# A change to a kernel

A Trainium2 kernel in raw Bass. Each change is traced through the code before it is run; then its result is given, and at the end why.

## The inputs

From the reference program:

~~~python
kernel_name = 'mk_flamingo_gated_d1_seqx_r4_7e499d'
~~~

The reference program's inputs, by name, type and shape:

~~~text
x: float32 [16, 128, 512]
ctx_2048: float32 [16, 128, 512]
g_xattn: float32 [1]
g_ffn: float32 [1]
L0_xattn_gamma: float32 []
L0_ffn_down_w: float32 [512, 256]
L0_ffn_down_b: float32 [256]
L0_ffn_up_w: float32 [256, 512]
L0_ffn_up_b: float32 [512]
L0_ffn_router_w: float32 [512, 8]
L0_ffn_router_b: float32 [8]
L0_ffn_shared_w1: float32 [256, 256]
L0_ffn_shared_b1: float32 [256]
L0_ffn_shared_w2: float32 [256, 256]
L0_ffn_shared_b2: float32 [256]
L0_ffn_core_w: float32 [512, 512]
L0_ffn_core_b: float32 [512]
L0_ffn_e0_w1: float32 [256, 256]
L0_ffn_e0_b1: float32 [256]
L0_ffn_e0_w2: float32 [256, 256]
L0_ffn_e0_b2: float32 [256]
L0_ffn_e1_w1: float32 [256, 512]
L0_ffn_e1_b1: float32 [512]
L0_ffn_e1_w2: float32 [512, 256]
L0_ffn_e1_b2: float32 [256]
L0_ffn_e2_w1: float32 [256, 768]
L0_ffn_e2_b1: float32 [768]
L0_ffn_e2_w2: float32 [768, 256]
L0_ffn_e2_b2: float32 [256]
L0_ffn_e3_w1: float32 [256, 1024]
L0_ffn_e3_b1: float32 [1024]
L0_ffn_e3_w2: float32 [1024, 256]
L0_ffn_e3_b2: float32 [256]
L0_ffn_e4_w1: float32 [256, 256]
L0_ffn_e4_b1: float32 [256]
L0_ffn_e4_w2: float32 [256, 256]
L0_ffn_e4_b2: float32 [256]
L0_ffn_e5_w1: float32 [256, 512]
L0_ffn_e5_b1: float32 [512]
L0_ffn_e5_w2: float32 [512, 256]
L0_ffn_e5_b2: float32 [256]
L0_ffn_e6_w1: float32 [256, 768]
L0_ffn_e6_b1: float32 [768]
L0_ffn_e6_w2: float32 [768, 256]
L0_ffn_e6_b2: float32 [256]
L0_ffn_e7_w1: float32 [256, 1024]
L0_ffn_e7_b1: float32 [1024]
L0_ffn_e7_w2: float32 [1024, 256]
L0_ffn_e7_b2: float32 [256]
~~~

## The kernel

This version passes the check below. Parts that the changes do not touch are left out, as marked.

~~~python
from contextlib import ExitStack
import numpy as np
import concourse.bass as bass
from concourse import mybir
F32 = mybir.dt.float32
F16 = mybir.dt.float16
U32 = mybir.dt.uint32
I32 = mybir.dt.int32
ALU = mybir.AluOpType
ACT = mybir.ActivationFunctionType
AX = mybir.AxisListType
P = 128
B, D, L = 16, 128, 512
# ... lines 14 to 39 left out
G4 = 4
# ... lines 41 to 54 left out
class Tally:
    def __init__(self, sem, step=1):
        self.sem, self.step, self.value, self.at = sem, step, 0, {}
    def plan(self, *key, n=1):
        self.value += self.step * n
        self.at[key] = self.value
class Clock:
    def __init__(self, eng, period, setup, apart=False):
        self.eng, self.turn, self.period, self.setup = eng, None, period, setup
        self.apart = apart
    def wait(self, tally, *key, apart=False):
        if key not in tally.at:
            assert self.turn is None and key[0] < 0
            return
        v = tally.at[key]
        if self.turn is not None:
            later = (key[0] + self.period,) + key[1:]
            v = v + self.turn * (tally.at[later] - v)
            if apart or self.apart:
                v = self.eng.to_reg(v)
                self.eng.wait_ge(self.setup.sem, self.setup.value)
        self.eng.wait_ge(tally.sem, v)
    def index(self, n):
        return n if self.turn is None else n + self.turn * self.period
def pack(inputs):
# ... lines 80 to 87 left out
    col = lambda n: f(g(n)).reshape(-1, P).T
# ... lines 89 to 134 left out
def program(nc, x, ctx_kv, gx, gf, gamma, wall, bcol, b2, rw, rb, upb, coreb, const, ones, out):
    x1s = nc.dram_tensor("x1_rows", [B, P, L], F32, kind="Internal").ap()
    us = nc.dram_tensor("u_rows", [B, P, L], F32, kind="Internal").ap()
    sq = nc.dram_tensor("q_scratch", [B, P, PARTS, L], F16, kind="Internal").ap()
    sk = nc.dram_tensor("k_scratch", [B, P, PARTS, L], F16, kind="Internal").ap()
    sd = nc.dram_tensor("den_scratch", [B, 2, NH, L], F32, kind="Internal").ap()
    with ExitStack() as whole:
        ps = lambda n, s, c: c.enter_context(nc.psum_tensor(n, s, F32))
        sb = lambda n, s, d=F32, c=whole: c.enter_context(nc.sbuf_tensor(n, s, d))
        sem = lambda n: whole.enter_context(nc.semaphore(n))
# ... lines 145 to 152 left out
        with ExitStack() as c:
            parts_a, ends = attention(nc, c, keep, sb, ps, sem, x, ctx_kv, gx, gf, gamma, wall, const, ones, x1s, us, sq, sk, sd)
        with ExitStack() as c:
            parts_b = ffn(nc, c, keep, sb, ps, sem, ends, x1s, us, bcol, b2, rw, rb, upb, coreb, const, out)
# ... lines 157 to 168 left out
def attention(nc, c, keep, sb, ps, sem, x, ctx_kv, gx, gf, gamma, wall, const, ones, x1s, us, sq, sk, sd):
# ... lines 170 to 204 left out
    T = lambda n, step=1: Tally(sem(n), step)
    t_cst, t_gates, t_one, t_vt, t_gate = T("a_cst", 16), T("a_gates", 16), T("a_ones", 16), T("a_vt"), T("a_gate")
    t_x, t_c, t_wl = ([T(f"{n}_in{i}", 16) for i in range(2)] for n in ("x", "ctx", "w"))
    t_sq, t_sk = T("q_out", 16), T("k_out", 16)
    t_stk = [[T(f"stack_in{g}_{i}", 16) for i in range(2)] for g in range(2)]
    t_m = [T(f"max_row_in{g}", 16) for g in range(2)]
    t_ds, t_dc, t_rs, t_rb = T("den_out", 16), T("den_in", 16), T("recip_out", 16), T("recip_in", 16)
    t_st, t_xr, t_us = T("x1_out", 16), T("x_again", 16), T("u_out", 16)
    t_nat, t_ring, t_pv = T("pe_nat"), T("pe_ring"), T("pe_pv")
    t_use, t_ev = T("act_ring"), T("act_evac")
    t_max, t_dve, t_pool = T("dve_max"), T("dve_small"), T("pool")
    t_cst.plan("all")
    t_lead, t_lead_k = T("dve_lead"), T("act_lead")
    for what in ("veps", "qf", "qh", "ql"):
# ... lines 219 to 263 left out
    def pool_jobs(w):
# ... lines 265 to 274 left out
        if 2 <= w < B + 2:
            jobs += [(w - 2, "att"), (w - 2, "x1")]
        return jobs
    for w in range(-1, B + 3):
# ... lines 279 to 282 left out
        if w + 1 < B:
            for t_ in (t_x[(w + 1) % 2], t_c[(w + 1) % 2]):
                t_.plan(w + 1)
            for t_ in (t_sq, t_sk):
                t_.plan(w + 1, n=2)
# ... lines 288 to 293 left out
        if 2 <= w < B + 2:
            t_ds.plan(w - 2, n=2)
            t_rb.plan(w - 2)
            for t_ in (t_dc, t_rs, t_xr):
                t_.plan(w - 2)
# ... lines 299 to 302 left out
    def over_windows(eng, body, tail, apart=False):
        ck = Clock(eng, 2, t_cst, apart)
# ... lines 305 to 310 left out
        ck.turn = None
# ... lines 312 to 314 left out
    late = {}
    def sync(sp, tail):
# ... lines 317 to 340 left out
        def body(ck, w):
            b, t, s = w + 1, w - 2, w - 3
            if w < 0:
# ... lines 344 to 349 left out
                sp.dma_start(cst[:, :], const[:, 0:NCONST]).then_inc(t_cst.sem, 16)
# ... lines 351 to 366 left out
            if t >= 0:
                ck.wait(t_pool, t - 1, "x1")
# ... lines 369 to 376 left out
            elif b < B:
                for side in (1, 0):
                    scr, hl, high, t_, last = ((sq, qhl, 0, t_sq, "ql"), (sk, khl, 1, t_sk, "kl"))[side]
# ... lines 380 to 383 left out
                    sp.dma_start(scr[ck.index(b), :, 0:2], hl[b % 2][:, :, :]).then_inc(t_.sem, 16)
                    sp.dma_start(scr[ck.index(b), :, 2], hl[b % 2][:, high, :]).then_inc(t_.sem, 16)
# ... lines 386 to 388 left out
            if t >= 0:
                ck.wait(t_rs, t)
                ck.wait(t_pool, t - 1, "att")
# ... lines 392 to 421 left out
        late["sync"] = last_x1, last_u
        over_windows(sp, body, tail, apart=True)
    def tensor(pe, tail):
        pe.wait_ge(t_cst.sem, 16)
# ... lines 426 to 559 left out
    def vector(dve, tail):
# ... lines 561 to 571 left out
        def small(ck, b, what):
# ... lines 573 to 579 left out
            elif what == "xstats":
                ck.wait(t_pool, b, "x1")
# ... lines 582 to 590 left out
        def body(ck, w):
# ... lines 592 to 602 left out
            for job in todo:
                tail.get(job, lambda: None)()
                small(ck, *job)
        def last_stats():
            for what in ("xstats", "xaggr"):
                small(Clock(dve, 2, t_cst), B - 1, what)
        late["vector"] = last_stats
        over_windows(dve, body, tail)
    def gpsimd(pool, tail):
        pool.memset(minus_half[:, :], -0.5).then_inc(t_vt.sem, 1)
        def job(ck, b, what):
# ... lines 614 to 616 left out
            if what == "na":
                ck.wait(t_ev, b, 1)
                ck.wait(t_pool, b - 1, "att")
# ... lines 620 to 626 left out
            elif what == "att":
# ... lines 628 to 630 left out
            elif what == "x1":
                ck.wait(t_xr, b)
                ck.wait(t_pool, b, "att")
# ... lines 634 to 664 left out
                done(pool.tensor_scalar(v[:, 3:4], v[:, 2:3], SCALE, None, ALU.mult))
            elif what == "qf":
                ck.wait(t_pool, b, "rs")
                if b == 1:
                    pool.wait_ge(t_lead.sem, t_lead.at["ql",])
                done(pool.tensor_scalar(qf[:, :], xt[i], v[:, 0:1], v[:, 3:4], ALU.add, ALU.mult))
            elif what == "qh":
                ck.wait(t_pool, b, "qf")
                ck.wait(t_sq, b - 2)
                done(pool.tensor_scalar(qhl[i][:, 0, :], qf[:, :], 1.0, 1.0, ALU.mult, ALU.mult))
            elif what == "ql":
                ck.wait(t_pool, b, "qh")
                done(pool.tensor_tensor(qhl[i][:, 1, :], qf[:, :], qhl[i][:, 0, :], ALU.subtract))
            elif what == "kh":
                ck.wait(t_c[b % 2], b)
                ck.wait(t_sk, b - 2)
                done(pool.tensor_scalar(khl[i][:, 1, :], ct[i], 1.0, 1.0, ALU.mult, ALU.mult))
            elif what == "kl":
                if b == 0:
                    pool.wait_ge(t_lead_k.sem, t_lead_k.at["kh",])
                else:
                    ck.wait(t_pool, b, "kh")
                done(pool.tensor_tensor(khl[i][:, 0, :], ct[i], khl[i][:, 1, :], ALU.subtract))
            elif what == "whi":
                ck.wait(t_wl[i], b)
                done(pool.tensor_copy(whi[:, bass.ds(ck.index(b) * WCH, WCH)], wst[i]))
            elif what == "wlo":
                ck.wait(t_pool, b, "whi")
                cols = bass.ds(ck.index(b) * WCH, WCH)
                done(pool.tensor_tensor(wlo[:, cols], wst[i], whi[:, cols], ALU.subtract))
# ... lines 695 to 701 stand in the diff
                pool.memset(keep["zs"][:, :], 0.0).then_inc(t_vt.sem, 1)
                pool.wait_ge(t_cst.sem, 16)
                pool.wait_ge(t_gate.sem, 1)
                pool.tensor_tensor(gate[:, 5:6], gate[:, 3:4], gate[:, 2:3], ALU.mult).then_inc(t_gate.sem, 1)
                pool.wait_ge(t_gate.sem, 2)
                pool.tensor_scalar(cme[:, 0:2], cst[:, K_ME:K_ME + 2], gate[:, 5:6], None, ALU.mult).then_inc(t_gate.sem, 1)
                pool.wait_ge(t_gate.sem, 3)
# ... lines 709 to 715 stand in the diff
    def free_scores(eng):
        eng.wait_ge(t_ring.sem, t_ring.at[B - 1, "st", 7, 3])
    def free_early(eng):
        eng.wait_ge(t_ring.sem, t_ring.at[B - 2, "st", 7, 3])
        eng.wait_ge(t_pv.sem, t_pv.at[B - 2, 7])
        eng.wait_ge(t_sq.sem, t_sq.value)
        eng.wait_ge(t_sk.sem, t_sk.value)
    def free_products(eng):
        eng.wait_ge(t_pv.sem, t_pv.value)
        eng.wait_ge(t_use.sem, t_use.value)
        eng.wait_ge(t_ev.sem, t_ev.value)
    def free_hosts(eng):
        eng.wait_ge(t_pool.sem, t_pool.at[B - 2, "wlo"])
        eng.wait_ge(t_ring.sem, t_ring.at[B - 1, "vt", 1])
    def free_weights(eng):
        eng.wait_ge(t_pool.sem, t_pool.at[B - 1, "wlo"])
    def free_last(eng):
        eng.wait_ge(t_st.sem, t_st.value)
        eng.wait_ge(t_us.sem, t_us.value)
    def free_sums(eng):
        eng.wait_ge(t_pool.sem, t_pool.at[B - 1, "nb"])
        eng.wait_ge(t_ds.sem, t_ds.value)
    def free_merged(eng):
        eng.wait_ge(t_pool.sem, t_pool.at[B - 1, "att"])
    def stored(eng, b):
        eng.wait_ge(t_st.sem, t_st.at[b,])
        eng.wait_ge(t_us.sem, t_us.at[b,])
    def scores_read(eng):
        eng.wait_ge(t_max.sem, t_max.value)
    return ({"sync": sync, "tensor": tensor, "scalar": scalar, "vector": vector, "gpsimd": gpsimd},
            {"stacks": free_stacks, "early": free_early, "products": free_products, "hosts": free_hosts, "weights": free_weights, "sums": free_sums, "merged": free_merged, "last": free_last,
             "stored": stored, "scores": scores_read, "scores_done": free_scores, "late": late})
def ffn(nc, c, keep, sb, ps, sem, ends, x1s, us, bcol, b2, rw, rb, upb, coreb, const, out):
# ... lines 749 to 778 left out
    gcur, to = A("gcur", [P, 4, 2]), A("to", [P, 2, 2], U32)
# ... lines 780 to 783 left out
    row_of = lambda r, i: rows[i] if i < 2 or r else firsts[i - 2]
# ... lines 785 to 788 left out
    XB = A("XB", [P, G4, L])
    ysb = [A(f"ysb{i}", [P, 2, LAT]) for i in range(2)]
    acc = A("acc", [P, B, LAT])
    quarter = lambda r: acc[:, G4 * r:G4 * r + G4, :].rearrange("p t c -> p (t c)").bitcast(F16)
    rows += [quarter(3)[:, i * ROW:(i + 1) * ROW] for i in range(2)]
    firsts = [XB[:, :, :].rearrange("p t c -> p (t c)").bitcast(F16)[:, i * ROW:(i + 1) * ROW] for i in range(2)]
    sa = [y[:, :, :].rearrange("p a c -> p (a c)") for y in ysb]
    xb, ub = [X, XB, X, XB], [XA, XA, u, XA]
    flat = lambda v: v[:, :, :].rearrange("p a c -> p (a c)")
    gT = [flat(XA).bitcast(F16)[:, i * 1024:(i + 1) * 1024].rearrange("p (k q) -> p k q", k=4) for i in range(4)]
    uv = flat(u).bitcast(F16)
    ah, al = ([uv[:, (2 * k + i) * 1024:(2 * k + i + 1) * 1024].rearrange("p (n q) -> p n q", n=4) for i in range(2)] for k in range(2))
    af = [flat(X)[:, i * 1024:(i + 1) * 1024].rearrange("p (n q) -> p n q", n=4) for i in range(2)]
    zrow = zs[:, :]
    lane = lambda n: acc[:, 2 * (n % 8):2 * (n % 8) + 2, :]
    blank = flat(u)[:, 0:ROW].rearrange("p (a c) -> p a c", a=2)
    xl = [uf[:, k, :] for k in range(LB)] + [gf_[:, 0, :], gf_[:, 1, :], flat(gh).bitcast(F32), flat(gl).bitcast(F32)]
    xl += [XA[:, k, :] for k in range(G4)]
    oh, ol = ([flat(v)[:, i * 1024:(i + 1) * 1024].rearrange("p (k q) -> p k q", k=2) for i in range(2)] for v in (uh, ul))
    Y = [ps(f"Y{i}", [P, G4, LAT], c) for i in range(2)]
    EH = [ps(f"EH{i}", [P, 2, L], c) for i in range(2)]
    H = [EH[i // 2][:, i % 2, :] for i in range(4)]
    N = [Y[i // 2][:, 2 * (i % 2):2 * (i % 2) + 2, :].rearrange("p t q -> p (t q)") for i in range(4)]
    RT = [Y[1][:, 2 * i:2 * i + 2, :].rearrange("p t q -> p (t q)").bitcast(F16) for i in range(2)]
    EY = [Y[1][:, 2 * i:2 * i + 2, :] for i in range(2)]
    T = lambda n, step=1: Tally(sem(n), step)
    t_in, t_xs = T("f_in", 16), T("f_xb_out", 16)
    t_xx, t_uu = ([T(f"{n}{i}", 16) for i in range(2)] for n in ("f_x", "f_u"))
    t_in.plan("all", n=5)
    t_col = T("f_column_in", 16)
    t_in2 = T("f_in2", 16)
    t_in2.plan("all", n=2)
    t_pe, t_act, t_dve, t_pool = T("f_pe"), T("f_act"), T("f_dve"), T("f_pool")
    t_sc = [T(f"scatter_out{i}", 16) for i in range(G4)]
    t_zr = T("zero_rows", 16)
    t_gt = [T(f"block_in{i}", 16) for i in range(4)]
    t_mt = [T(f"meta_in{i}", 16) for i in range(4)]
    t_ad = [T(f"y_added{i}", 16) for i in range(2)]
    t_as, t_dz = T("sums_out", 16), T("dump_zero", 16)
    t_dz.plan("all", n=B + 2)
    t_al = [T(f"sums_in{n}", 16) for n in range(8)]
    t_xl = [T(f"xb_in{i}", 16) for i in range(12)]
    t_o = T("f_out", 16)
    R_ = lambda names: [("r", n) for n in names]
    route_a = [f"max{t}" for t in range(G4)] + [f"idx{t}" for t in range(G4)] + ["ef", "m1", "m2", "ms", "cs", "ca"]
    route_p = ["psum", "prcp", "q2", "p2s", "dz"]
    route_b = ["rk", "p1", "p2", "sl", "su"]
    route_c = ["g1", "g2", "G1", "G2", "Gi", "G"]
    route_t = ["pn", "pr", "pq"]
    tables = ["nf", "nz", "ni", "nb", "H", "c1", "c2", "c3", "ex", "dx", "A", "M1", "r1", "M2", "r2", "pki", "D", "valid",
              "e", "h", "t", "f", "b", "sub", "ro0", "ro1", "ro2", "ro", "wo0", "wo", "bo0", "bo"]
    four = lambda name: [(name, k) for k in range(4)]
    def seq(engine, r):
        cur = lambda ops: [(r, *o) for o in ops if r < NG]
        old = lambda ops: [(r - 1, *o) for o in ops if r > 0]
        if r == 0:
            return [(0, *o) for o in {
                "pe": four("uT") + [("lg", 0), ("lt", 0), ("h", 0), ("h", 1), ("rk", 0)] + four("rt") + [("gt", 0)],
                "act": [("pexp", 1), ("e2", 0), ("h", 0), ("h", 1)] + four("gu") + four("guh") + four("row") + [("gt", 0)],
                "dve": four("uf") + [("lpc", 0)] + four("ul") + R_(["lred", "lb", "lmx", "lsub", "lcl"] + route_a + route_p) +
                       [("gl", 0), ("gl", 1)] + R_(route_c) + four("meta") + R_(route_b) + [("gul", 0), ("gul", 1), ("gtl", 0), ("gul", 2), ("gul", 3)],
                "pool": four("uhp") + [("gh", 0), ("gh", 1)] + four("sc"),
            }[engine]]
        last = r == NG - 1
        older = lambda ops: [(r - 2, *o) for o in ops if r > 1]
        if engine == "pe":
            ahead = cur(four("uT")) + older([("y", 1)]) + old([("a", 0), ("a", 1)]) + \
                cur([("lg", 0), ("lt", 0), ("h", 0), ("h", 1), ("rk", 0)] + ([("tot", 0)] if last else [])) + \
                (old([("y", 0)]) + cur(four("rt")) + old([("core", 0)]) if last else old([("y", 0), ("core", 0)]) + cur(four("rt"))) + \
                cur([("gt", 0)]) + old([("core", 1), ("core", 2)])
            if last:
                return ahead + old([("y", 1)]) + cur([("a", 0), ("a", 1)]) + old([("core", 3)]) + cur([("y", 0), ("y", 1)])
            return ahead + old([("core", 3)])
        if engine == "act":
            ahead = cur([(n, k) for k in range(LB) for n in ("uT", "uh")]) + old([("a", 0), ("sah", 0)]) + cur([("lg", 0)]) + \
                old([("a", 1), ("sah", 1)]) + older([("acc", 0), ("acc", 1)]) + cur([("pexp", 1), ("h", 0), ("gh", 0), ("h", 1), ("gh", 1), ("e2", 0)]) + \
                cur(four("row") + [("gt", 0)] + four("gu"))
            if last:
                return ahead + old([("acc", 0), ("acc", 1)]) + cur([("a", 0), ("sah", 0), ("a", 1), ("sah", 1)] + four("guh") + [("acc", 0), ("acc", 1)])
            return ahead + cur(four("guh"))
        if engine == "dve":
            low = lambda i: cur([("gl", i)]) if r == 1 else []
            ahead = cur(four("ul")) + old([("sal", 0)]) + cur(R_(["lred", "lb", "lmx", "lsub", "lcl"] + route_a)) + low(0) + \
                cur(R_(route_t + route_p)) + low(1) + cur(R_(route_b)) + (cur(R_(tables[:2])) if last else []) + \
                cur(R_(route_c) + four("meta")) + old([("sal", 1), ("core", 0)]) + cur([("gtl", 0)]) + old([("core", 1)]) + \
                (cur(R_(tables[2:])) if last else []) + old([("core", 2)])
            return ahead + (cur([("sal", 0), ("sal", 1)]) if last else []) + old([("core", 3)]) + cur(four("gul"))
        return cur(([("gl", 0), ("gl", 1)] if r > 1 else []) + four("sc"))
    ENGINES = (("pe", t_pe), ("act", t_act), ("dve", t_dve), ("pool", t_pool))
    BODIES = range(NG)
    for name, tally in ENGINES:
        for o in [o for r in BODIES for o in seq(name, r)]:
            if o[1] != "sc":
                tally.plan(*o)
    for r in range(NG):
        t_xx[r % 2].plan(r)
        t_uu[r % 2].plan(r)
        for t in range(G4):
            t_sc[t].plan(r, t, n=2)
        if r < NG - 1:
            t_xs.plan(r, n=G4)
    early = {(0, "uT", k): k for k in range(LB)}
    early |= {(0, "lg", 0): 0, (0, "lt", 0): 1, (0, "h", 0): 2, (0, "h", 1): 3}
    moved = {(t_act, (0, "lg", 0)): (t_dve, (0, "lpc", 0))}
    for o in [(r, *o) for r in range(NG) for o in (("sah", 0), ("sah", 1), ("pexp", 1), ("e2", 0))]:
        moved[t_pool, o] = t_act, o
    for o in [(r, "gh", k) for r in range(1, NG) for k in range(2)]:
        moved[t_pool, o] = t_act, o
    for o in [(r, "gl", k) for r in range(2, NG) for k in range(2)]:
        moved[t_dve, o] = t_pool, o
    for k in range(LB):
        moved[t_act, (0, "uT", k)] = t_dve, (0, "uf", k)
        moved[t_act, (0, "uh", k)] = t_pool, (0, "uhp", k)
    ring = []
    for o in [o for r in BODIES for o in seq("pe", r) if o not in early]:
        if o[1] in ("uT", "lg", "lt", "h", "a", "gt", "core", "rk", "tot"):
            ring.append(o)
    place = {o: n for n, o in enumerate(ring)}
    bank = lambda *o: N[early[o]] if o in early else H[place[o] % 4]
    t_ah, t_sum = T("f_high"), T("f_sum")
    for j in range(NJ):
        t_gt[j % 4].plan(j)
        t_mt[j % 4].plan(j)
        t_ad[j % 2].plan(j, n=2)
        for n in range(2):
            t_act.plan("E", j, n)
            t_dve.plan("E", j, n)
            t_ah.plan("E", j, n)
            if n == 0 and j >= 1:
                t_dve.plan("E", j - 1, "y")
    t_dve.plan("E", NJ - 1, "y")
    for j in range(NJ + 1):
# ... lines 921 to 925 left out
    t_bc, t_gc, t_to = T("f_bcur"), T("f_gcur"), T("f_to")
    for j in range(NJ):
        for t_ in (t_bc, t_gc, t_to):
            t_.plan(j)
# ... lines 930 to 945 left out
            t_act.plan("C", n, "oh")
            t_dve.plan("C", n, "ol")
        else:
            t_dve.plan("C", n, FIN)
            t_o.plan("C", n)
    token = lambda n: Y[n % 4 // 2][:, 2 * (n % 2), :].rearrange("p (k q) -> p k q", k=2)
    piece = lambda v, n: v[n // G4 % 2][:, :, n % G4 * P:(n % G4 + 1) * P]
    where = {t: (xl[n], n) for n, t in enumerate(C_ORDER[4:])}
    for n, t in enumerate(C_ORDER[4:]):
        t_xl[n].plan(t)
    def summands(n):
        one, two = (lane(n)[:, k, :] for k in range(2))
        return one, one, two
    t_z, t_zd, t_zp = T("f_z"), T("f_zd"), T("f_zp")
    def wait(eng, tally, *key):
        tally, key = moved.get((tally, key), (tally, key))
        if key in tally.at:
            eng.wait_ge(tally.sem, tally.at[key])
        else:
            assert key[0] in (-1, NG) or key[0] == "C" and key[1] < 0, key
    def sync(sp):
        def load_u(r):
            ends["stored"](sp, (r + 1) * G4 - 1)
            if r in (1, 3):
                wait(sp, t_pe, (0, 0, 0, 1)[r], "uT", LB - 1)
            elif r == 2:
                sp.wait_ge(t_z.sem, 4)
            sp.dma_start(ub[r][:, :, :], us[r * G4:(r + 1) * G4].rearrange("t p q -> p t q")).then_inc(t_uu[r % 2].sem, 16)
        def load_x(r):
            ends["stored"](sp, (r + 1) * G4 - 1)
            if r == 1:
                ends["products"](sp)
                for i in (2, 3):
                    wait(sp, t_sc[i], 0, i)
            if r >= 2:
                wait(sp, t_xs, r - 2)
            sp.dma_start(xb[r][:, :, :], x1s[r * G4:(r + 1) * G4].rearrange("t p q -> p t q")).then_inc(t_xx[r % 2].sem, 16)
        def in_15():
            ends["hosts"](sp)
            load_u(0)
            load_x(0)
        def in_16():
            load_u(1)
        def before_17():
            ends["scores_done"](sp)
            sp.dma_start(cs2[:, :], const[:, NCONST:NCONST + NCONST2]).then_inc(t_in2.sem, 16)
            sp.dma_start(tabs[:, :], bcol[:, NTS + 2:NTS + 2 + 8 * sum(HALVES)]).then_inc(t_in2.sem, 16)
        def column_in():
            sp.dma_start(bc[:, :], bcol[:, 0:NTS + 2]).then_inc(t_col.sem, 16)
        def spare_zeros():
            for lane_ in range(2):
                sp.dma_start(by_token[:, B:B + 2, lane_, :], zrow.unsqueeze(1).broadcast_to([P, 2, LAT])).then_inc(t_dz.sem, 16)
        def zeros_out(ck, w):
            sp.dma_start(by_token[:, ck.index(w), 1, :], zrow).then_inc(t_dz.sem, 16)
        def tables_in():
            for dst, src in ((b2s[:, :], b2), (rws[:, :, :], rw), (tb[:, :], upb.partition_broadcast(P)),
                             (lp[:, :], coreb.partition_broadcast(P)),
                             (rbb[:, :, :], rb.unsqueeze(0).broadcast_to([G4, E]).partition_broadcast(P))):
                sp.dma_start(dst, src).then_inc(t_in.sem, 16)
        def rest():
            last_x1, last_u = ends["late"]["sync"]
            load_u(2)
            last_u()
            last_x1()
            load_u(3)
            def sums(r):
                wait(sp, t_act, r, "acc", 1)
                sp.dma_start(by_token[:, G4 * r:G4 * r + G4, 0, :], acc[:, G4 * r:G4 * r + G4, :]).then_inc(t_as.sem, 16)
            blocks = lambda d: d.rearrange("(a p) c -> p a c", p=P)
            def fillers():
                wait(sp, t_dve, NG - 1, "r", "nz")
                for e in range(E):
                    v = sp.value_load(nz[0:1, e:e + 1], min_val=e * REGION, max_val=e * REGION + ROWS)
                    sp.dma_start(blocks(gsc[bass.ds(v, BLK), :]), blank).then_inc(t_zr.sem, 16)
            def store_x(r, t):
                wait(sp, t_dve, r, "core", t)
                sp.dma_start(xbs[r * G4 + t], xb[r][:, t, :]).then_inc(t_xs.sem, 16)
            for r in range(NG - 1):
                if 1 <= r < NG - 2:
                    load_x(r + 1)
                if r == NG - 2:
                    sp.wait_ge(t_zd.sem, 10)
                    sp.dma_start(blocks(gsc[DUMP:DUMP + BLK, :]), blank).then_inc(t_zr.sem, 16)
                for t in range(G4):
                    if r == 0 and t == 1:
                        load_x(1)
                    if r == NG - 2 and t == 0:
                        fillers()
                    if r == NG - 2 and t >= 2:
                        continue
                    store_x(r, t)
                if r < NG - 2:
                    sums(r)
            wait(sp, t_dve, NG - 1, "r", "ro")
            wait(sp, t_pe, NG - 1, "uT", LB - 1)
            def all_rows_out():
                for i in range(G4):
                    sp.wait_ge(t_sc[i].sem, t_sc[i].value)
                sp.wait_ge(t_zr.sem, 16 * (E + 1))
            place_of = lambda j: sp.value_load(ro[0:1, j:j + 1], min_val=0, max_val=DUMP)
            def load(j, at):
                if j >= 4:
                    wait(sp, t_pe, "E", j - 4, "h", 1)
                sp.dma_start_transpose(gT[j % 4], gsc[bass.ds(at, BLK), 0:LAT].bitcast(F16)).then_inc(t_gt[j % 4].sem, 16)
                if j >= 4:
                    sp.wait_ge(t_gc.sem, t_gc.at[j - 4,])
                    sp.wait_ge(t_to.sem, t_to.at[j - 4,])
                sp.dma_start(meta[j % 4][:, :, :], blocks(gsc[bass.ds(at, BLK), LAT:LAT + META])).then_inc(t_mt[j % 4].sem, 16)
            ahead = [place_of(j) for j in range(3)]
            all_rows_out()
            for j in range(3):
                load(j, ahead[j])
                if j == 0:
                    store_x(NG - 2, 2)
                    store_x(NG - 2, 3)
            sums(NG - 2)
            sums(NG - 1)
            sp.wait_ge(t_xs.sem, t_xs.value)
            wait(sp, t_dve, NG - 1, "gul", LB - 1)
            wait(sp, t_pe, NG - 1, "a", 1)
            xloads = C_ORDER[4:12]
            for j in range(NJ - 3):
                load(j + 3, place_of(j + 3))
                if j == 4:
                    load_x(NG - 1)
                if j >= 3 and j % 3 == 0 and xloads:
                    t = xloads.pop(0)
                    sp.dma_start(where[t][0], xbs[t]).then_inc(t_xl[where[t][1]].sem, 16)
            assert not xloads
            wait(sp, t_pe, "E", NJ - 1, "h", 1)
            for s in range(2):
                sp.wait_ge(t_ad[s].sem, t_ad[s].value)
# ... lines 1078 to 1089 left out
            sp.wait_ge(t_o.sem, t_o.value)
        return {"zeros": zeros_out, "spare zeros": spare_zeros, "column table": column_in, "tables": tables_in, (B - 1, "column"): in_15, (B, "loads"): in_16, B + 1: before_17}, rest
    def tensor(pe):
# ... lines 1093 to 1247 left out
        def rows_0(lo, hi):
            if lo == 0:
                ends["scores"](pe)
            for k in range(lo, hi):
                do(0, "uT", k)
        def logits_0():
            pe.wait_ge(t_in.sem, t_in.value)
            do(0, "lg", 0)
        def rest():
            ends["products"](pe)
# ... lines 1258 to 1260 left out
            for o in seq("pe", 0):
                if o in early:
                    continue
                if o[1] == "rk":
                    pe.wait_ge(t_in2.sem, t_in2.value)
# ... lines 1266 to 1309 left out
    def scalar(act):
        def do(r, name, i):
            if (r, name, i) in place or (r, name, i) in early:
                src = bank(r, name, i)
                wait(act, t_pe, r, name, i)
            if name == "uT":
                wait(act, t_act, r - 1, "guh", i)
                wait(act, t_dve, r - 1, "gul", i)
                m = act.copy(uf[:, i, :], src)
            elif name == "uh":
                wait(act, t_pe, r - 1, "h", 1)
                m = act.copy(uh[:, i, :], bank(r, "uT", i))
            elif name == "lg":
                wait(act, t_pe, r - 1, "lt", 0)
                m = act.copy(lp[:, :], src)
            elif name == "h":
                wait(act, t_pool, r - 1, "gh", i)
                wait(act, t_dve, r - 1, "gl", i)
                m = act.activation(gf_[:, i, :], src, ACT.Gelu, bias=bc[:, NTS + i:NTS + i + 1])
            elif name == "a":
                wait(act, t_pool, r - 1, "sah", i)
                wait(act, t_dve, r - 1, "sal", i)
                b_ = FIRST[E] + i
                m = act.activation(sa[i], src, ACT.Gelu, bias=bc[:, b_:b_ + 1])
            elif name == "gu":
                wait(act, t_dve, r, "ul", i)
                wait(act, t_pe, r, "lg", 0)
                wait(act, t_act, r, "uT", i)
                m = act.activation(uf[:, i, :], uf[:, i, :], ACT.Gelu)
            elif name == "guh":
                wait(act, t_act, r, "gu", i)
                wait(act, t_pe, r - 1, "core", G4 - 1)
# ... lines 1342 to 1348 stand in the diff
            elif name == "pexp":
                wait(act, t_dve, r, "r", "lcl")
                if r:
                    m = act.activation(pe_[:, :, :], lg[:, :, :], ACT.Tanh, scale=0.5)
                else:
                    m = act.activation(pe_[:, :, :], lg[:, :, :], ACT.Exp)
            elif name == "e2":
                wait(act, t_dve, r, "r", "dz")
                m = act.activation(red[:, 4, :], red[:, 3, :], ACT.Tanh, scale=0.5)
            elif name == "gh":
                wait(act, t_act, r, "h", i)
                wait(act, t_pe, r - 1, "rt", G4 - 1)
                m = act.copy(gh[:, i, :], gf_[:, i, :])
            elif name == "sah":
                wait(act, t_act, r, "a", i)
                wait(act, t_pe, r - 1, "y", i)
                if r == 0 and i == 0:
                    act.wait_ge(t_z.sem, 6)
                m = act.mul(sah[i], sa[i], 0.1)
            elif name == "gt":
                if r >= 2:
                    wait(act, t_pe, r - 2, "y", 1)
                m = act.copy(GT[r % 2][:, :], src[0:32 * STACK, :])
            elif name == "acc":
                wait(act, t_pe, r, "y", 1)
                if r == NG - 1 and i == 0:
                    wait(act, t_sc[2], r, 2)
                    wait(act, t_sc[3], r, 3)
                if r == 0 and i == 1:
                    ends["merged"](act)
                m = act.copy(acc[:, G4 * r + 2 * i:G4 * r + 2 * i + 2, :], Y[0][:, 2 * i:2 * i + 2, :])
# ... lines 1380 to 1391 left out
        def rest():
            do(0, "e2", 0)
            ends["products"](act)
            for r in BODIES:
                for o in seq("act", r):
                    if r == 0 and o[1] in ("pexp", "e2"):
                        continue
                    if o == (0, "a", 0):
                        ends["sums"](act)
                    do(*o)
                    if o == (0, "guh", 3):
                        act.wait_ge(t_z.sem, 4)
                        act.wait_ge(t_dz.sem, t_dz.value)
# ... lines 1405 to 1409 left out
            act.wait_ge(t_in2.sem, t_in2.value)
            act.wait_ge(t_xs.sem, t_xs.value)
# ... lines 1412 to 1439 left out
        def exponents_0():
            ends["early"](act)
            do(0, "pexp", 1)
        return {"biases": biases, (B, "sums"): exponents_0}, rest
    def vector(dve):
# ... lines 1445 to 1655 left out
        def do(r, name, i):
            if name == "uf":
                wait(dve, t_pe, 0, "uT", i)
                m = dve.tensor_copy(uf[:, i, :], bank(0, "uT", i))
            elif name == "lpc":
                dve.wait_ge(t_zp.sem, 1)
                wait(dve, t_pe, 0, "lg", 0)
                m = dve.tensor_copy(lp[:, :], bank(0, "lg", 0))
            elif name == "ul":
                wait(dve, t_act, r, "uT", i)
                wait(dve, t_act, r, "uh", i)
                wait(dve, t_pe, r - 1, "h", 1)
                m = dve.tensor_tensor(ul[:, i, :], uf[:, i, :], uh[:, i, :], ALU.subtract)
            elif name == "gl":
                wait(dve, t_act, r, "h", i)
                wait(dve, t_pool, r, "gh", i)
                m = dve.tensor_tensor(gl[:, i, :], gf_[:, i, :], gh[:, i, :], ALU.subtract)
            elif name == "gul":
                wait(dve, t_act, r, "guh", i)
                m = dve.tensor_tensor(gul[:, i, :], uf[:, i, :], guh[:, i, :], ALU.subtract)
            elif name == "sal":
                wait(dve, t_pool, r, "sah", i)
                m = dve.scalar_tensor_tensor(out=sal[i], in0=sa[i], scalar=0.1, in1=sah[i],
                                             op0=ALU.mult, op1=ALU.subtract)
            elif name == "gtl":
                wait(dve, t_act, r, "gt", 0)
                low = GT[r % 2][32:64, :]
                m = dve.tensor_tensor(low, bank(r, "gt", 0)[32:64, :], low, ALU.subtract)
            elif name == "meta":
                if r == 1 and i == 2:
# ... lines 1686 to 1692 stand in the diff
                wait(dve, t_xx[r % 2], r)
                src = bank(r, "core", i) if (r, "core", i) in place else H[i]
                m = dve.scalar_tensor_tensor(out=xb[r][:, i, :], in0=src, scalar=gate[:, 4:5],
                                             in1=xb[r][:, i, :], op0=ALU.mult, op1=ALU.add)
            elif name == "r":
                m = route(r, i)
            m.then_inc(t_dve.sem, 1)
        def constant_terms():
            dve.wait_ge(t_z.sem, 1)
            for e in range(E):
                n = slice(FIRST[e], FIRST[e] + TILES[e])
                m = dve.tensor_copy(gbh[:, n, e], gb[:, n])
            m.then_inc(t_z.sem, 1)
            dve.wait_ge(t_z.sem, 2)
            for e in range(E):
                n = slice(FIRST[e], FIRST[e] + TILES[e])
                m = dve.tensor_tensor(gbl[:, n, e], gb[:, n], gbh[:, n, e], ALU.subtract)
            m.then_inc(t_z.sem, 1)
        ops_0 = seq("dve", 0)
        upto = lambda o: ops_0.index(o) + 1
        def set_up():
            ends["early"](dve)
            ends["weights"](dve)
            for o in ops_0[:LB]:
                do(*o)
            dve.memset(gbh[:, :, :], 0.0).then_inc(t_zd.sem, 1)
            dve.memset(gbl[:, :, :], 0.0).then_inc(t_zd.sem, 1)
            dve.wait_ge(t_in.sem, t_in.value)
            dve.tensor_tensor(rbb[:, :, :], rbb[:, :, :], cst[:, K_COST:K_COST + G4 * E].rearrange("p (t e) -> p t e", t=G4),
                              ALU.subtract).then_inc(t_zd.sem, 1)
# ... lines 1723 to 1736 left out
        def rest():
            ends["products"](dve)
            dve.memset(hc[:, :, :], 0.0).then_inc(t_zd.sem, 1)
            dve.wait_ge(t_zd.sem, 8)
            dve.wait_ge(t_in2.sem, t_in2.value)
            for r in BODIES:
# ... lines 1743 to 1747 left out
                for o in (ops_0[upto((0, "gl", 1)):] if r == 0 else seq("dve", r)):
                    do(*o)
                    if o == (1, "ul", LB - 1):
                        ends["late"]["vector"]()
# ... lines 1752 to 1771 left out
            token_sum(0)
            for kind, n in C_STEPS:
                if kind == TURN:
                    if n + 1 < G4:
                        token_sum(n + 1)
                    wait(dve, t_act, "C", n, "oh")
                    dve.tensor_tensor(piece(ol, n), token(n), piece(oh, n), ALU.subtract).then_inc(t_dve.sem, 1)
                    continue
                t = C_ORDER[n]
                wait(dve, t_pe, "C", n, FIN)
                dst = XB[:, t - 12, :] if t >= 12 else where[t][0]
                if t < 12:
                    wait(dve, t_xl[where[t][1]], t)
                dve.scalar_tensor_tensor(out=dst, in0=H[n % G4], scalar=gate[:, 4:5], in1=dst,
                                         op0=ALU.mult, op1=ALU.add).then_inc(t_dve.sem, 1)
        def collect(j):
            wait(dve, t_mt[j % 4], j)
            if j >= 2:
                wait(dve, t_ad[j % 2], j - 2)
            dve.tensor_scalar(to[:, j % 2, :], meta[j % 4][:, :, META - 1], float(j % 2), None, ALU.add).then_inc(t_to.sem, 1)
            wait(dve, t_pe, "E", j, "y")
            dve.wait_ge(t_gc.sem, t_gc.at[j,])
            dve.tensor_tensor(ysb[j % 2][:, :, :], EY[j % 2], gcur[:, j % 4, :].unsqueeze(2).broadcast_to([P, 2, LAT]),
                              ALU.mult).then_inc(t_dve.sem, 1)
        return {(B - 2, "recip"): set_up, (B - 2, "xstats"): select_0, (B - 1, "recip"): low_0}, rest
    def gpsimd(pool):
        cast = lambda dst, src, by=1.0: pool.tensor_scalar(dst, src, by, 1.0, ALU.mult, ALU.mult)
        def do(r, name, i):
            if name == "sc":
                wait(pool, t_dve, r, "meta", i)
                wait(pool, t_act, r, "row", i)
                wait(pool, t_dve, r, "r", "su")
                for k in range(2):
                    pool.indirect_dma_start(out=gsc[:, :], out_offset=bass.IndirectOffsetOnAxis(ap=slots[:, r, k, i:i + 1], axis=0),
                                            in_=row_of(r, i).bitcast(F32), in_offset=None).then_inc(t_sc[i].sem, 16)
                return
            if name == "uhp":
                wait(pool, t_dve, 0, "uf", i)
                m = cast(uh[:, i, :], uf[:, i, :])
            elif name == "gh":
                wait(pool, t_act, r, "h", i)
                m = cast(gh[:, i, :], gf_[:, i, :])
            elif name == "gl":
                wait(pool, t_act, r, "h", i)
                wait(pool, t_act, r, "gh", i)
                m = pool.tensor_tensor(gl[:, i, :], gf_[:, i, :], gh[:, i, :], ALU.subtract)
            m.then_inc(t_pool.sem, 1)
        ops_0 = seq("pool", 0)
        def some(*names):
            def run():
                for o in ops_0:
                    if o[1:] in names or o[1] in names:
                        if o == (0, "uhp", 0):
                            ends["stacks"](pool)
                        elif o == (0, "gh", 0):
                            ends["early"](pool)
                        do(*o)
            return run
        def output_bias():
            pool.wait_ge(t_in.sem, t_in.value)
            pool.tensor_tensor(tb[:, :], tb[:, :], lp[:, :], ALU.add).then_inc(t_zp.sem, 1)
            pool.wait_ge(t_zp.sem, 1)
# ... lines 1834 to 1845 stand in the diff
                if j >= 2:
                    wait(pool, t_ad[j % 2], j - 2)
                elif j == 0:
                    pool.wait_ge(t_as.sem, t_as.value)
                    pool.wait_ge(t_dz.sem, t_dz.value)
                for a in range(2):
                    pool.indirect_dma_start(out=ysum[:, :], out_offset=bass.IndirectOffsetOnAxis(ap=to[:, j % 2, a:a + 1], axis=0),
                                            in_=ysb[j % 2][:, a, :], in_offset=None, compute_op=ALU.add).then_inc(t_ad[j % 2].sem, 16)
            for j in range(NJ):
                add(j)
            for n in range(G4, B):
                wait(pool, t_al[n % 8], "C", n)
                pool.tensor_tensor(*summands(n), ALU.add).then_inc(t_pool.sem, 1)
        return {(1, "whi"): output_bias, (B - 3, "xnegm"): some(("uhp", 0), ("uhp", 1)),
                (B - 2, "att"): some(("uhp", 2), ("uhp", 3)), (B - 2, "xnegm"): some("gh")}, rest
    return {"sync": sync, "tensor": tensor, "scalar": scalar, "vector": vector, "gpsimd": gpsimd}
def kernel(**inputs):
    import concourse.bacc as bacc
    from concourse.bass_utils import run_bass_kernel_spmd
    nc = bacc.Bacc("TRN2", target_bir_lowering=False, num_devices=1)
    wall, bcol, b2, rw = pack(inputs)
    g = lambda n: np.ascontiguousarray(inputs[n])
    data = {
        "x": g("x"), "ctx_kv": g("ctx_2048"), "gx": g("g_xattn"), "gf": g("g_ffn"),
        "gamma": g("L0_xattn_gamma").reshape(1), "wall": wall, "bcol": bcol, "b2": b2, "rw": rw,
        "rb": g("L0_ffn_router_b"), "upb": g("L0_ffn_up_b"), "coreb": g("L0_ffn_core_b"),
        "const": constants(), "ones": np.ones((1, 2 * QUADS * L), np.float16),
    }
    args = {n: nc.dram_tensor(f"in_{n}", a.shape, mybir.dt.from_np(a.dtype), kind="ExternalInput").ap()
            for n, a in data.items()}
    out = nc.dram_tensor("out_0", (B, D, L), F32, kind="ExternalOutput").ap()
# ... lines 1877 to 1879 left out
~~~

## The check

Each version is built for the chip and then run in the instruction-level simulator with its race detector on. The run must end, and the outputs must be finite and agree with the reference within bounds. A version can fail by a data race, a semaphore race, a deadlock, NaN or inf, wrong values, a read of memory that it has not written, or a refusal by the build. The simulator fills memory that was never written with NaN and refuses most reads of bytes that still belong to an earlier tile. The race detector takes semaphore waits and drains, with what follows from them, as order. Queue order serves between TensorE's matmuls and transposes, except in the row-tile case below; on another engine it does not order a compute instruction's write after an earlier compute instruction's read, whatever the distance. It also counts as data races, when nothing orders them, two engines on one PSUM bank and 32-partition quadrant, reads included; two matmuls from different row tiles of one tiling mode into one bank and quadrant; and two Pool instructions in which different Q7 cores both read or both write the same 16 partitions, the cores being counted from each operand's start partition. A wait on an engine's compute instruction covers its earlier compute instructions. Most reads of SBUF or PSUM bytes last written under another tensor's name are refused, padding included.

## Change 1, to the kernel above

~~~diff
--- before.py
+++ after.py
@@ -695,7 +695,8 @@
         def body(ck, w):
             for k in pool_jobs(w):
                 tail.get(k, lambda: None)()
-                job(ck, *k)
+                if k not in ((B - 1, "att"), (B - 1, "x1")):
+                    job(ck, *k)
             if w < 0:
                 for i in range(2):
                     pool.memset(VT[i][:, :, :, :, :], 1.0).then_inc(t_vt.sem, 1)
@@ -709,7 +710,10 @@
         def last_norm():
             for what in ("xnegm", "xveps", "xrstd", "u", "x1t"):
                 job(Clock(pool, 2, t_cst), B - 1, what)
-        late["gpsimd"] = last_norm
+        def last_rows():
+            for what in ("att", "x1"):
+                job(Clock(pool, 2, t_cst), B - 1, what)
+        late["gpsimd"] = last_rows, last_norm
         over_windows(pool, body, tail, apart=True)
     def free_stacks(eng):
         eng.wait_ge(t_ring.sem, t_ring.at[B - 2, "st", 7, 3])
@@ -1342,7 +1346,8 @@
                 m = act.copy(guh[:, i, :], uf[:, i, :])
             elif name == "row":
                 wait(act, t_pe, r, "rt", i)
-                wait(act, t_sc[i], r - 1, i)
+                if r != 1 or i < 2:
+                    wait(act, t_sc[i], r - 1, i)
                 if r == 1 and i == 2:
                     ends["last"](act)
                 m = act.copy(row_of(r, i)[:, 0:2 * LAT], RT[i % 2][:, 0:2 * LAT])
@@ -1686,7 +1691,8 @@
                     ends["last"](dve)
                 wait(dve, t_dve, r, "r", "G")
                 wait(dve, t_dve, r, "r", "Gi")
-                wait(dve, t_sc[i], r - 1, i)
+                if r != 1 or i < 2:
+                    wait(dve, t_sc[i], r - 1, i)
                 m = dve.tensor_copy(row_of(r, i).bitcast(F32)[:, LAT:LAT + META], Gp[:, i, 0:META])
             elif name == "core":
                 wait(dve, t_pe, r, "core", i)
@@ -1834,12 +1840,15 @@
             pool.tensor_scalar(tb[:, :], tb[:, :], gate[:, 4:5], 1.0, ALU.mult, ALU.mult).then_inc(t_zp.sem, 1)
             pool.wait_ge(t_zp.sem, 2)
         def rest():
+            last_rows, last_norm = ends["late"]["gpsimd"]
             for r in BODIES:
                 for o in seq("pool", r):
                     if r or o[1] == "sc":
                         do(*o)
-                    if o == (0, "sc", 1):
-                        ends["late"]["gpsimd"]()
+                    if o == (0, "sc", 0):
+                        last_rows()
+                    elif o == (0, "sc", 2):
+                        last_norm()
             def add(j):
                 wait(pool, t_dve, "E", j, "y")
                 pool.wait_ge(t_to.sem, t_to.at[j,])
~~~

### Trace

1. The diff, hunk by hunk.
- Pool `body`: skips `(15,"att")` and `(15,"x1")` in the attention windows.
- `last_rows` is added beside `last_norm`, and `late["gpsimd"]` becomes a pair.
- Act `row`: for r == 1, i in {2, 3}, the wait on `t_sc[i]` for `(0, i)` is dropped.
- Dve `meta`: the same wait is dropped for the same r and i.
- Pool `rest`: `last_rows` runs after `(0,"sc",0)`, and `last_norm` moves from after `sc 1` to after `sc 2`.

2. Does the count on attention's `t_pool` still match its plan? `pool_jobs` appends `(w-2,"att"), (w-2,"x1")` last, and b = 15 is reached in window 17. The next increments of that tally on Pool are `xnegm`, `xveps`, `xrstd`, `u`, `x1t` for 15, from `last_norm`. The scatters between them increment `t_sc`, and the `tail` hooks increment ffn's own `f_pool` or `f_zp`. The order att, x1, xnegm... is preserved, so `t_pool.at` still names the right values.

3. Clock of the moved jobs. `job(Clock(pool, 2, t_cst), 15, what)` has `turn` None, so `index(15)` is 15 and `wait` uses plain values. `last_norm` already takes that form. The pair is unpacked in the order it was packed. Operands and engine are unchanged, so legality raises nothing new. `tail.get(k)` still runs for the skipped keys, and no gpsimd hook is printed for them.

4. Deadlock through `sc 0`? Pool now blocks at `(0,"sc",0)` on `meta 0`, `row 0` and `su` before running att 15. The printed consumers of att or x1 of 15 on the other engines are these:
- `xstats` on dve, in `last_stats` after `(1,"ul",3)`, later than all of dve's body r = 0;
- `ends["merged"]` at act `(0,"acc",1)`, which `older(...)` puts in body r = 2;
- `last_x1` on SP in `rest`, whose lines are left out.

Route, rows and metadata of r = 0 show no wait on att 15. `ends["sums"]` asks for `nb` and `t_ds`, both before att. No cycle appears.

5. Deadlock through `sc 2`? `last_norm` now follows `sc 2`, which needs `row(0,2)`, `meta(0,2)` and PE's `rt`. For r = 0 the row's `t_sc` key is `(-1, i)`, which has no plan and passes. `ends["last"]` is tested only at r == 1. It waits for the stores of u and x1 of 15, issued by SP from Pool's `last_norm`, and dve supplies the statistics after `(1,"ul",3)`, ahead of `meta(1,2)`. The chain goes one way.

6. Are bytes read by att 15 or x1 15 overwritten earlier than before? The explicit guards remain: `merged` before `acc[2:4]` is written, `last` before `rows[2]` is used, and the SP load of `XB` after `last_x1()`. The rows and metas of r = 0 carried no printed wait on att 15 in the old order either. For these bytes the new looseness is that the issue of `sc 0` no longer follows att 15 or x1 15. Its completion lets act write `rows[0]` in r = 1, the same bytes (a slice of `acc[12:16]`) already written in r = 0. The allocation lines are left out, so an overlap there cannot be proved or excluded; the printed lines show none.

7. The dropped waits, data side. `row_of(r, i)` gives `firsts[i-2]` (in `XB`) for r = 0, i ≥ 2, and `rows[i]` for r = 1. So `row(1,2)` does not overwrite what `sc(0,2)` reads, and no write-after-read on the row buffers opens. `rows[2]` itself is covered by `ends["last"]` on act. The dve branch at `r == 1 and i == 2` likewise calls `ends["last"](dve)`.

8. The dropped waits, semaphore side. `t_sc[t].plan(r, t, n=2)` gives `t_sc[2]` the values 32, 64, 96, 128 for r = 0..3. Who waits on 32? SP's `load_x(1)`: `for i in (2, 3): wait(sp, t_sc[i], 0, i)`, before it writes `XB`, which holds `firsts`. The question is whether the increments of `sc(1,2)` can count towards that 32.

Formerly `row(1,2)` and `meta(1,2)` waited for `t_sc[2]` ≥ 32, and `sc(1,2)` waits for both, so its 32 increments came strictly after those of `sc(0,2)`. Now `sc(1,2)` waits for `meta(1,2)`, `row(1,2)` and `su` of r = 1. Their printed waits are PE `rt`, `ends["last"]`, `G` and `Gi`, none reached from the completion of `sc(0,2)`.

9. Is there another path from completion of `sc(0,2)` to issue of `sc(1,2)`? Pool issues `sc(0,2)`, runs `last_norm`, then issues `sc(0,3)`, `sc(1,0)`, `sc(1,1)`, `sc(1,2)`. The waits of `row(1,0)` and `row(1,1)` concern `t_sc[0]` and `t_sc[1]` only. `ends["last"]` covers `t_st` and `t_us`, which are other DMAs.

Could SP pass `load_x(1)` first? It runs after `store_x(0, 0)`, which waits for dve `core(0,0)`. In dve's body r = 1 that comes after `four("meta")`, so SP's wait comes after `meta(1,3)`, and nothing in `sc(1,2)` waits for SP's `load_x(1)`. The wait and the new increments are concurrent.

10. Does queue order on Pool help? The Trainium skill's DMA page says completion is not ordered between DMAs, even through one engine and queue, and that two DMAs in flight sharing a semaphore let a wait be met by the later one's early increments. With 16 engines each adding 1, 24 from `sc(0,2)` and 8 from `sc(1,2)` make 32 while part of `firsts[0]` is still being read. `load_x(1)` could then overwrite `XB` under the scatter.

`t_sc[3]` has the same hole and a tighter gap, because `sc(0,3)` follows `last_norm`. The later waits, 64 at `row(2,2)`, precede the issue of `sc(2,2)` and stay exact.

11. Weighing. The moved jobs keep their counts and show no cycle. The fault is the ambiguous 32 on `t_sc[2]` and `t_sc[3]`: unordered increments of r = 0 and r = 1 can both satisfy SP's wait. It is structural and does not need unlucky timing to be recorded as a semaphore race; the data race on `XB` only follows from it. Actual values would most likely be right. The doubt left is whether the detector takes DMAs of one queue as ordered in their increments. The forecast is a semaphore race.

Verdict before the run: it fails with a semaphore race (chance of passing: 24 in 100).

### Result

The version failed with a semaphore race.

~~~text
SemaphoreRace: SP (I-703) waits for semaphore $150 scatter_out2 >= 32, which can be met by Pool (I-17430) (incremented it to 16), Pool (I-17433) (incremented it to 32) and also by Pool (I-17476) (incremented it to 48), Pool (I-17479) (incremented it to 64): on hardware the wait may pass after either.
~~~

## Trying a fix

Steps 8 and 9 found this: the SP wait for `scatter_out2` >= 32 is the one in `load_x(1)`; 16 and 32 come from `sc(0,2)`, 48 and 64 from `sc(1,2)`. `scatter_out3` has the same hole. Pool must wait for round 0's count before issuing round 1's scatters.

~~~diff
--- before.py
+++ after.py
@@ -1805,4 +1805,6 @@
         def do(r, name, i):
             if name == "sc":
+                if r == 1 and i >= 2:
+                    wait(pool, t_sc[i], 0, i)
                 wait(pool, t_dve, r, "meta", i)
                 wait(pool, t_act, r, "row", i)
~~~

With Pool waiting for 32 before it issues `sc(1,2)` or `sc(1,3)`, their increments are ordered after those that `load_x(1)` counts. Act and dve stay free of the dropped waits, and the moved jobs stay where the change put them. The awaited scatters are already issued, so no cycle or count change arises. What remains is a data race on left-out allocations or through an ordering lost with the dropped waits, hidden by the first message; that seems unlikely. Chance of passing: 85 in 100.

The patched version passed the check.

The run confirms that Pool's wait closes the hole in both tallies; the patched version was not run on a chip. The patch cures the fault: act and dve keep their freedom, while Pool gives up overlapping `sc(1,2)` and `sc(1,3)` with their round 0 scatters. "Pool must wait" is too strong: the old wait kept in `row` or `meta` alone would also order them, as `sc` waits for both.

## Why change 1 failed

The message applies this rule, and the Trainium skill's page "DMA: Bandwidth & Descriptors" warns that DMAs in flight on one semaphore can pass a wait early. Before the change, the waits in `row` and `meta` gave the second order.

On a chip, part of `firsts[0]` may still be being read when SP overwrites `XB`.

The trace in hindsight. Steps 8 to 10 decided it. Step 6 is false in "`rows[0]` ... (a slice of `acc[12:16]`)": `rows += [quarter(3)...]` appends to a list begun in left-out lines, and the wait on `t_sc[2]` and `t_sc[3]` before the last `acc` fits `rows[2]` and `rows[3]` as the slices. The conclusion does not rest on it.

Step 6 also left an overlap open for want of allocation lines; the patched version keeps the moved jobs and passes, so the check finds no race there. The doubt in step 11, whether the increments of one queue's DMAs count as ordered, is settled by the first run: they do not.

To carry over. When a wait between two rounds of DMAs on one semaphore is removed because their buffers differ, check whether any remaining wait still asks for the first round's count; the removed wait may be all that kept the second round's increments out of it.
